# A change to a kernel

A Trainium2 kernel in raw Bass. Each change is traced through the code before it is run; then its result is given, and at the end why.

## The inputs

From the reference program:

~~~python
kernel_name = 'mk_prb_d1_jaxref_r8_2837e1'
~~~

The reference program's inputs, by name, type and shape:

~~~text
L0_attn_hidden_states: float32 [8, 512, 128]
L0_attn_Wq: float32 [128, 128]
L0_attn_bq: float32 [128]
L0_attn_Wk: float32 [128, 128]
L0_attn_bk: float32 [128]
L0_attn_Wv: float32 [128, 128]
L0_attn_bv: float32 [128]
L0_attn_Wo: float32 [128, 128]
L0_attn_bo: float32 [128]
L0_attn_Wpk: float32 [128, 128]
L0_attn_bpk: float32 [128]
L0_attn_Wpq: float32 [128, 128]
L0_attn_bpq: float32 [128]
L0_attn_rel_emb: float32 [64, 128]
L0_attn_ln_g: float32 [128]
L0_attn_ln_b: float32 [128]
L0_ffn_router_w: float32 [8, 128]
L0_ffn_w1_w: float32 [8, 512, 128]
L0_ffn_w1_b: float32 [8, 512]
L0_ffn_w2_w: float32 [8, 128, 512]
L0_ffn_w2_b: float32 [8, 128]
L0_ffn_wg_w: float32 [8, 512, 128]
L0_ffn_wg_b: float32 [8, 512]
~~~

## The kernel

This version passes the check below. Parts that the changes do not touch are left out, as marked.

~~~python
from contextlib import ExitStack
import numpy as np
import concourse.bass as bass
# ... lines 4 to 9 stand in the diff
P = 128
B, S, H = 8, 512, 128
NH, HD = 16, 8
NT = S // P
SPAN = 32
NPOS = 2 * SPAN
E, F = 8, 512
NF = F // P
EPS = 1e-5
SCALE = 1.0 / float(np.sqrt(np.float32(HD * 3)))
SEQ_A = (0, 0, 1, 1, 0, 2)
SEQ_B = (0, 1, 0, 1, 2, 0)
KR = len(SEQ_A) * HD
REC_ROWS = KR + 3
REC_Q, REC_K63, REC_K0, REC_K = 0, 1, 2, 3
BLK = 64
BAND_HI = 57
BAND_LO = 64
NB = BAND_HI + BAND_LO + 1
TAIL = 2 * BLK - 1 - BAND_LO
WROW = NB + TAIL
PITCH = 264
WIN = 3 * BLK
QOFF = BAND_LO - BAND_HI
KSTART = QOFF + TAIL
BW = S + 2 * BLK
GH = 4
NG = B * NH // GH
LAG = 3
def bucket_rows():
    rel = np.arange(-(S - 1), S)
    mid = SPAN // 2
    a = np.where((rel < mid) & (rel > -mid), mid - 1, np.abs(rel)).astype(np.float32)
    lg = np.ceil(np.log(a / np.float32(mid)) / np.float32(np.log((2 * SPAN - 1) / mid))
                 * np.float32(mid - 1)) + mid
    b = np.where(a <= mid, rel, lg * np.sign(rel)).astype(np.int32)
    return np.clip(b + SPAN, 0, NPOS - 1)
def constants():
    rows = bucket_rows()
    at = lambda delta: rows[delta + S - 1]
    assert all(at(d) == NPOS - 1 for d in range(BAND_HI + 1, S)) and all(at(-d) == 0 for d in range(BAND_LO, S))
    pick_k = np.zeros((NPOS, NB + 2), np.float32)
    pick_q = np.zeros((NPOS, NB + 2), np.float32)
    for t in range(NB):
        pick_k[at(BAND_HI - t), t] += 1
        pick_q[at(t - BAND_LO), t] += 1
# ... lines 56 to 60 left out
    headmask = (np.arange(H)[:, None] // HD == np.arange(NH)[None, :]).astype(np.float32)
    before = np.broadcast_to(np.tril(np.ones((E, E), np.float32), -1).reshape(1, E * E), (P, E * E))
    return {"ident": np.eye(P, dtype=np.float32), "pick_k": pick_k, "pick_q": pick_q,
            "headmask": headmask, "before": np.ascontiguousarray(before)}
def chain(eng, sem, base, total):
    count = [0]
    def step(ins, wait=True):
        count[0] += 1
        assert count[0] <= total
        ins.then_inc(sem, 1)
        if wait:
            eng.wait_ge(sem, base + count[0])
    return step
def wait_apart(eng, passed, *waits):
    for sem, value in waits:
        eng.wait_ge(sem, value)
    eng.sem_inc(passed, 1)
def build(nc, a):
    with ExitStack() as top:
        dram = lambda name, shape, dt=F32: nc.dram_tensor(name, shape, dt, kind="Internal").ap()
        scratch = {
            "rec": dram("rec", [B * NH, REC_ROWS, 4 * S], BF16),
            "tab": dram("tab", [NH, KR, 2 * NB], BF16),
            "xnt": dram("xnt", [B, P, S]),
            "gate": dram("gate", [E, B * S]),
            "val": dram("val", [B, P, NH * NT * HD]),
            "skew": dram("skew", [GH, 2, NT * P * PITCH]),
            "ctx": dram("ctx", [B, S, H]),
            "yt": dram("yt", [B, P, S]),
# ... lines 90 to 92 left out
        setup_and_project(nc, a, scratch, ident)
        experts(nc, a, scratch)
        attention(nc, scratch, ident)
        output(nc, a, scratch, ident)
def setup_and_project(nc, a, scratch, ident):
    rec, tab = scratch["rec"], scratch["tab"]
    with ExitStack() as ctx:
        sb = lambda name, shape, dt=F32: ctx.enter_context(nc.sbuf_tensor("a_" + name, shape, dt))
        psb = lambda name: ctx.enter_context(nc.psum_tensor("a_ps_" + name, [P, S], F32))
        sem = lambda name: ctx.enter_context(nc.semaphore("a_" + name))
        names = ["Wq", "Wk", "Wv", "Wpk", "Wpq"]
        w = {n: sb(n, [P, H]) for n in names}
        bc = {n: sb(n, [P, H]) for n in ("bv_bc", "bpk_bc", "bpq_bc", "g_bc", "b_bc")}
        col = {n: sb(n, [P, 1]) for n in ("bq", "bk")}
        router = sb("router", [P, E])
        before = sb("before", [P, E * E])
        headmask = sb("headmask", [P, NH])
        pick = {n: sb(n, [NPOS, NB + 2]) for n in ("pick_k", "pick_q")}
        rel = sb("rel", [NPOS, H])
# ... lines 112 to 117 left out
        re = sb("re", [NPOS, H])
        ret = sb("ret", [P, NPOS])
        pos = sb("pos", [NPOS, 2, H])
# ... lines 121 to 125 left out
        x = sb("x", [P, NT, H])
        xn = sb("xn", [P, NT, H])
        xnt = sb("xnt", [P, S])
# ... lines 129 to 135 left out
        lg, ex, pr, sel, gt = (sb(n, [P, NT, E]) for n in ("lg", "ex", "pr", "sel", "gt"))
        big = sb("big", [P, NT, E, E])
        eq = sb("eq", [P, NT, E, E])
        mx, sm = sb("mx", [P, NT]), sb("sm", [P, NT])
        gts = sb("gts", [NT * E, P])
        ps_x, ps_q, ps_k, ps_v, ps_l, ps_w, ps_g = (psb(n) for n in "xqkvlwg")
        loaded, inited, xloaded, stored, ones_ready = (sem(n) for n in
                                                       ("loaded", "inited", "xloaded", "stored", "ones_ready"))
        dch, rstd_in, rstd_out, xn_ready = sem("dch"), sem("rstd_in"), sem("rstd_out"), sem("xn_ready")
        xnt_ps, xnt_ready, qk_ps, vl_ps, k_ready, far_ps, far_out = (sem(n) for n in (
            "xnt_ps", "xnt_ready", "qk_ps", "vl_ps", "k_ready", "far_ps", "far_out"))
        X_ready, high, rest, middle, low = (sem(n) for n in ("X_ready", "high", "rest", "middle", "low"))
        fhigh, frest, fmiddle, flow = (sem(n) for n in ("fhigh", "frest", "fmiddle", "flow"))
        val_ready, lg_ready, ex_ready, gt_ready, gt_ps, gts_ready = (sem(n) for n in (
            "val_ready", "lg_ready", "ex_ready", "gt_ready", "gt_ps", "gts_ready"))
        re_ready, ret_ps, ret_ready, pos_ps, pos_ready, tab_ps, tab_ready = (sem(n) for n in (
            "re_ready", "ret_ps", "ret_ready", "pos_ps", "pos_ready", "tab_ps", "tab_ready"))
        srstd_in, srstd_out, tables = sem("srstd_in"), sem("srstd_out"), sem("tables")
        sch, passed = sem("sch"), sem("passed")
        loads = [(ident[:, :], a["ident"]), (router[:, :], a["router_t"]), (before[:, :], a["before"]),
                 (headmask[:, :], a["headmask"]), (rel[:, :], a["rel_emb"])]
        loads += [(w[n][:, :], a[n]) for n in names]
        loads += [(bc[n][:, :], a[n]) for n in bc]
        loads += [(col[n][:, :], a[n + "_col"]) for n in col]
        loads += [(pick[n][:, :], a[n]) for n in pick]
        NLOAD = 16 * len(loads)
# ... lines 162 to 166 left out
        def _(sp):
            for dst, src in loads:
                sp.dma_start(dst, src).then_inc(loaded, 16)
            sp.wait_ge(ones_ready, 2)
            for slot in range(GH):
                for term in range(2):
                    dst = scratch["skew"][slot, term].rearrange("(t p c) -> p t c", t=NT, p=P)
                    sp.dma_start(dst, zeros[:, :].rearrange("p (t c) -> p t c", t=NT)).then_inc(inited, 16)
# ... lines 175 to 182 left out
            with sp.Fori(0, B) as b:
                sp.dma_start(x[:, :, :], a["x"][bass.ds(b, 1)].rearrange("o (t p) c -> p (o t) c", p=P)
                             ).then_inc(xloaded, 16)
                rec_b = rec[bass.ds(b * NH, NH)]
                sp.wait_ge(xnt_ready, b + 1)
                sp.dma_start(scratch["xnt"][bass.ds(b, 1)].rearrange("o p s -> (o p) s"), xnt[:, :]).then_inc(stored, 16)
                sp.wait_ge(val_ready, b + 1)
                sp.dma_start(scratch["val"][bass.ds(b, 1)].rearrange("o p c -> (o p) c"),
                             val[:, :, :, :].rearrange("p h t d -> p (h t d)")).then_inc(stored, 16)
                sp.wait_ge(gts_ready, b + 1)
                sp.dma_start(scratch["gate"][:, bass.ds(b * S, S)].rearrange("e (t k) -> t e k", t=NT),
# ... lines 194 to 199 left out
                wait_apart(sp, passed, (low, b + 1))
                for g in range(6):
                    rows = slice(g * HD, (g + 1) * HD)
# ... lines 203 to 205 left out
                wait_apart(sp, passed, (stored, (b + 1) * (16 * STORES)))
            sp.wait_ge(inited, 16 * (n_init + n_tab))
        @block.gpsimd
        def _(pool):
# ... lines 210 to 215 left out
            with pool.Fori(0, B) as b:
# ... lines 217 to 219 left out
        def _(pe):
            pe.wait_ge(loaded, NLOAD)
# ... lines 222 to 224 left out
            nc.tensor.matmul(ps_q[0:NPOS, 0:H], ret[:, :], w["Wpk"][:, :], start=True, stop=True)
            nc.tensor.matmul(ps_k[0:NPOS, 0:H], ret[:, :], w["Wpq"][:, :], start=True, stop=True).then_inc(pos_ps, 1)
# ... lines 227 to 230 left out
            with pe.Fori(0, B) as b:
                pe.wait_ge(xn_ready, b + 1)
                for t in range(NT):
                    last = nc.tensor.transpose(ps_x[:, t * P:(t + 1) * P], xn[:, t, :], ident[:, :])
                last.then_inc(xnt_ps, 1)
                pe.wait_ge(xnt_ready, b + 1)
                for t in range(NT):
                    tok = xnt[:, t * P:(t + 1) * P]
                    nc.tensor.matmul(ps_l[:, t * E:(t + 1) * E], tok, router[:, :], start=True, stop=True)
                    last = nc.tensor.matmul(ps_v[:, t * H:(t + 1) * H], tok, w["Wv"][:, :], start=True, stop=True)
                last.then_inc(vl_ps, 1)
                nc.tensor.matmul(ps_k[:, :], w["Wk"][:, :], xnt[:, :], start=True, stop=True)
                nc.tensor.matmul(ps_q[:, :], w["Wq"][:, :], xnt[:, :], start=True, stop=True).then_inc(qk_ps, 1)
# ... lines 244 to 247 left out
                nc.tensor.transpose(ps_g[0:NT * E, 0:P], gt[:, :, :].rearrange("p t e -> p (t e)"),
                                    ident[:, :]).then_inc(gt_ps, 1)
        @block.scalar
        def _(act):
            act.wait_ge(ret_ps, 1)
            nc.scalar.activation(ret[:, :], ps_x[:, 0:NPOS], ACT.Copy).then_inc(ret_ready, 1)
            act.wait_ge(tables, 5)
            with act.Fori(0, B) as b:
                act.wait_ge(xnt_ps, b + 1)
                nc.scalar.activation(xnt[:, :], ps_x[:, :], ACT.Copy).then_inc(xnt_ready, 1)
# ... lines 258 to 260 left out
                nc.scalar.activation(X[:, REC_K, :], ps_k[:, :], ACT.Identity, bias=col["bk"][:, :]).then_inc(k_ready, 1)
                nc.scalar.activation(X[:, REC_Q, :], ps_q[:, :], ACT.Identity, bias=col["bq"][:, :])
                nc.scalar.activation(X[:, REC_K63, :], ps_k[:, :], ACT.Identity, bias=bk63[:, :])
                nc.scalar.activation(X[:, REC_K0, :], ps_k[:, :], ACT.Identity, bias=bk0[:, :]).then_inc(X_ready, 1)
                act.wait_ge(X_ready, b + 1)
                nc.scalar.activation(XP[:, 0], X[:, :, :], ACT.Copy).then_inc(high, 1)
                act.wait_ge(far_ps, b + 1)
                nc.scalar.activation(far[:, :], ps_w[0:2 * NH, :], ACT.Copy).then_inc(far_out, 1)
                act.wait_ge(far_out, b + 1)
                nc.scalar.activation(farp[:, 0, :], far[:, :], ACT.Copy).then_inc(fhigh, 1)
                act.wait_ge(rest, b + 1)
                nc.scalar.activation(XP[:, 1], XR[:, :, :], ACT.Copy).then_inc(middle, 1)
                act.wait_ge(frest, b + 1)
                nc.scalar.activation(farp[:, 1, :], farr[:, :], ACT.Copy).then_inc(fmiddle, 1)
                act.wait_ge(gt_ps, b + 1)
                nc.scalar.activation(gts[:, :], ps_g[0:NT * E, 0:P], ACT.Copy).then_inc(gts_ready, 1)
                act.wait_ge(stored, (b + 1) * (16 * STORES))
        @block.vector
        def _(dve):
            def rstd(step, rows, cols, sent, returned, back):
                v, y, t1, t2, out = (m[0:rows, 0:cols] for m in (vv, r0, r1, r2, rs))
                dve.wait_ge(returned, back)
                step(nc.vector.tensor_tensor(t1, y, y, ALU.mult))
                step(nc.vector.tensor_tensor(t2, t1, v, ALU.mult))
                step(nc.vector.tensor_scalar(t1, t2, -0.5, 1.5, ALU.mult, ALU.add))
                step(nc.vector.tensor_tensor(out, t1, y, ALU.mult))
            dve.wait_ge(loaded, NLOAD)
# ... lines 288 to 292 left out
            step(nc.vector.tensor_scalar(re[:, :], rel[:, :], mv[0:NPOS, 0, 0:1], rs[0:NPOS, 0:1], ALU.subtract, ALU.mult))
            step(nc.vector.tensor_tensor(re[:, :], re[:, :], bc["g_bc"][0:NPOS, :], ALU.mult))
            nc.vector.tensor_tensor(re[:, :], re[:, :], bc["b_bc"][0:NPOS, :], ALU.add).then_inc(re_ready, 1)
            dve.wait_ge(pos_ps, 1)
            nc.vector.tensor_tensor(pos[:, 0, :], ps_q[0:NPOS, 0:H], bc["bpk_bc"][0:NPOS, :], ALU.add)
            nc.vector.tensor_tensor(pos[:, 1, :], ps_k[0:NPOS, 0:H], bc["bpq_bc"][0:NPOS, :], ALU.add).then_inc(pos_ready, 1)
# ... lines 299 to 303 left out
            step(nc.vector.tensor_tensor(tabr[:, :, :], diffs, tabp[:, 0], ALU.subtract))
            step(nc.vector.tensor_copy(tabp[:, 1], tabr[:, :, :]))
            nc.vector.tensor_tensor(tabp[:, 2], tabr[:, :, :], tabp[:, 1], ALU.subtract).then_inc(tables, 1)
            nc.vector.tensor_tensor(bk63[:, :], col["bk"][:, :], tabf[:, 0, NB:NB + 1], ALU.add).then_inc(tables, 1)
            nc.vector.tensor_tensor(bk0[:, :], col["bk"][:, :], tabf[:, 0, NB + 1:NB + 2], ALU.add).then_inc(tables, 1)
            for f in range(2):
                nc.vector.tensor_scalar(wfar[:, f, :], headmask[:, :], tabf[:, 1, NB + f:NB + f + 1], None,
                                        ALU.mult).then_inc(tables, 1)
            dve.wait_ge(tables, 5)
            L = 20
            with dve.Fori(0, B) as b:
                step = chain(dve, dch, b * L, L)
                dve.wait_ge(xloaded, (b + 1) * 16)
                for t in range(NT):
                    step(nc.vector.bn_stats(st[:, t, :], x[:, t, :]), wait=False)
                wait_apart(dve, passed, (dch, b * L + NT))
                for t in range(NT):
                    step(nc.vector.bn_aggr(mv[:, t, :], st[:, t, :]), wait=t == NT - 1)
                nc.vector.tensor_scalar_add(vv[:, :], mv[:, :, 1], EPS).then_inc(rstd_in, 1)
                rstd(step, P, NT, rstd_in, rstd_out, b + 1)
                for t in range(NT):
                    ins = nc.vector.tensor_scalar(xn[:, t, :], x[:, t, :], mv[:, t, 0:1], rs[:, t:t + 1],
                                                  ALU.subtract, ALU.mult)
                ins.then_inc(xn_ready, 1)
                dve.wait_ge(vl_ps, b + 1)
                step(nc.vector.tensor_reduce(mx[:, :], ps_l[:, 0:NT * E].rearrange("p (t e) -> p t e", e=E), AX, ALU.max))
                nc.vector.tensor_tensor(lg[:, :, :], ps_l[:, 0:NT * E].rearrange("p (t e) -> p t e", e=E),
                                        mx[:, :].unsqueeze(2).to_broadcast([P, NT, E]), ALU.subtract).then_inc(lg_ready, 1)
                nc.vector.tensor_tensor(val[:, :, :, :].rearrange("p h t d -> p t h d"),
                                        ps_v[:, :].rearrange("p (t h d) -> p t h d", t=NT, h=NH),
                                        bc["bv_bc"][:, :].rearrange("p (h d) -> p h d", h=NH).unsqueeze(1).to_broadcast(
                                            [P, NT, NH, HD]), ALU.add).then_inc(val_ready, 1)
                dve.wait_ge(ex_ready, b + 1)
                step(nc.vector.tensor_reduce(sm[:, :], ex[:, :, :], AX, ALU.add))
                step(nc.vector.reciprocal(mx[:, :], sm[:, :]))
                step(nc.vector.tensor_tensor(pr[:, :, :], ex[:, :, :], mx[:, :].unsqueeze(2).to_broadcast([P, NT, E]), ALU.mult))
                other = pr[:, :, :].unsqueeze(2).to_broadcast([P, NT, E, E])
                own = pr[:, :, :].unsqueeze(3).to_broadcast([P, NT, E, E])
                nc.vector.tensor_tensor(big[:, :, :, :], other, own, ALU.is_gt)
                step(nc.vector.tensor_tensor(eq[:, :, :, :], other, own, ALU.is_equal))
                flat = lambda m: m[:, :, :, :].rearrange("p t e f -> p t (e f)")
                step(nc.vector.tensor_tensor(flat(eq), flat(eq), before[:, :].unsqueeze(1).to_broadcast([P, NT, E * E]), ALU.mult))
                step(nc.vector.tensor_tensor(big[:, :, :, :], big[:, :, :, :], eq[:, :, :, :], ALU.add))
                step(nc.vector.tensor_reduce(sel[:, :, :], big[:, :, :, :], AX, ALU.add))
                nc.vector.scalar_tensor_tensor(out=gt[:, :, :], in0=sel[:, :, :], scalar=2.0, in1=pr[:, :, :],
                                               op0=ALU.is_lt, op1=ALU.mult).then_inc(gt_ready, 1)
                dve.wait_ge(high, b + 1)
                nc.vector.tensor_tensor(XR[:, :, :], X[:, :, :], XP[:, 0], ALU.subtract).then_inc(rest, 1)
                dve.wait_ge(fhigh, b + 1)
                nc.vector.tensor_tensor(farr[:, :], far[:, :], farp[:, 0, :], ALU.subtract).then_inc(frest, 1)
                dve.wait_ge(middle, b + 1)
                nc.vector.tensor_tensor(XP[:, 2], XR[:, :, :], XP[:, 1], ALU.subtract).then_inc(low, 1)
                dve.wait_ge(fmiddle, b + 1)
                nc.vector.tensor_tensor(farp[:, 2, :], farr[:, :], farp[:, 1, :], ALU.subtract).then_inc(flow, 1)
                dve.wait_ge(stored, (b + 1) * (16 * STORES))
def experts(nc, a, scratch):
    with ExitStack() as ctx:
# ... lines 361 to 470 stand in the diff
        sb = lambda name, shape, dt=F32: ctx.enter_context(nc.sbuf_tensor("c_" + name, shape, dt))
        psb = lambda name: ctx.enter_context(nc.psum_tensor("c_ps_" + name, [P, S], F32))
        sem = lambda name: ctx.enter_context(nc.semaphore("c_" + name))
        recs = [sb(f"rec{i}", [REC_ROWS, GH, 4 * S], BF16) for i in range(2)]
        tabs = [sb(f"tab{i}", [KR, GH, 2 * NB], BF16) for i in range(2)]
        terms = [sb(f"terms{i}", [P, 2, NT, WROW]) for i in range(2)]
        wide = [sb(f"wide{j}", [P, 2, NT, BW]) for j in range(GH)]
        prob = sb("prob", [P, 4, S])
        probt = [sb(f"probt{i}", [P, GH, NT, S]) for i in range(2)]
        low = sb("low", [P, 16])
        rsum = sb("rsum", [P, GH, NT])
        rinv = [sb(f"rinv{i}", [P, GH, NT]) for i in range(2)]
        vin = sb("vin", [P, GH * NT, HD])
        vz = sb("vz", [P, GH * NT, 32])
        osb = sb("osb", [P, S])
        cout = sb("cout", [P, NT, GH * HD])
        ps_c, ps_o = psb("c"), psb("o")
        ps_s = [psb(f"s{i}") for i in range(4)]
        ps_t = [psb(f"t{i}") for i in range(2)]
        rec_in = [sem(f"rec_in{i}") for i in range(2)]
        rk_in = [sem(f"rk_in{i}") for i in range(2)]
        skew_out = [sem(f"skew_out{j}") for j in range(GH)]
        skew_in = [sem(f"skew_in{j}") for j in range(GH)]
        cleared, corners, v_in, v_ready, ctx_out = (sem(n) for n in ("cleared", "corners", "v_in", "v_ready", "ctx_out"))
        cq_ps, ck_ps, cq_sb, ck_sb, tails = sem("cq_ps"), sem("ck_ps"), sem("cq_sb"), sem("ck_sb"), sem("tails")
        s_ready, m_ready, p_ready, t_ready = sem("s_ready"), sem("m_ready"), sem("p_ready"), sem("t_ready")
        evac = {"dve": sem("evac_dve"), "act": sem("evac_act")}
        pv_done, o_sb, o_t, c_ready = sem("pv_done"), sem("o_sb"), sem("o_t"), sem("c_ready")
        r_ready, passed = sem("r_ready"), sem("passed")
        TILES = GH * NT
        on_dve = [t for t in range(TILES) if t % NT == 1]
        on_act = [t for t in range(TILES) if t not in on_dve]
        PV_AT = (2, 4, 6, 8)
        OUT_AT, FLIP_AT, NORM_AT = 9, 11, 12
        def evacuated(eng, g, t):
            who, mine = ("dve", on_dve) if t in on_dve else ("act", on_act)
            eng.wait_ge(evac[who], g * len(mine) + mine.index(t) + 1)
        def after(G):
            return G[0] + 1, 1 - G[1]
        def before(G):
            return G[0] - 1, 1 - G[1]
# ... lines 512 to 515 left out
        def groups(eng, run):
            run((0, 0), True, False)
            run((1, 1), False, False)
            with eng.Fori(1, NG // 2 - 1) as u:
# ... lines 520 to 523 left out
        def reused(eng, sem, value):
            if not isinstance(value, int) or value > 0:
                eng.wait_ge(sem, value)
        block = ctx.enter_context(nc.Block())
        @block.sync
        def _(sp):
            def load_rec(G):
                g, side = G
                mine = rec[bass.ds(g * GH, GH)].rearrange("h r c -> r h c")
                into = recs[side]
                hg = g % (NH // GH)
                sp.dma_start(tabs[side][:, :, :], tab[bass.ds(hg * GH, GH)].rearrange("h r c -> r h c")).then_inc(rec_in[side], 16)
                sp.dma_start(into[:, :, 0:S], mine[:, :, 0:S]).then_inc(rec_in[side], 16)
                sp.dma_start(into[0:KR, :, 3 * S:4 * S], mine[0:KR, :, 3 * S:4 * S]).then_inc(rec_in[side], 16)
                sp.dma_start(into[:, :, S:3 * S], mine[:, :, S:3 * S]).then_inc(rk_in[side], 16)
            def read_skew(G, j, fresh=False):
                g = G[0]
                if not fresh:
                    wait_apart(sp, passed, (s_ready, (g - 1) * TILES + (j + 1) * NT))
                    wait_apart(sp, passed, (m_ready, (g - 1) * TILES + (j + 1) * NT))
                wait_apart(sp, passed, (skew_out[j], (g + 1) * 32))
                for half in range(2):
                    for term in range(2):
                        flat = skew[j, term]
                        src = bass.AP(flat.tensor, flat.offset + half * BLK * PITCH + term * KSTART,
                                      [[PITCH, BLK], [P * PITCH, NT], [1, WIN]])
                        whole = wide[j][half * BLK:(half + 1) * BLK, term, :, :]
                        dst = bass.AP(whole.tensor, whole.offset + half * BLK,
                                      [list(whole.ap[0]), [BW + P, NT], [1, WIN]])
                        sp.dma_start(dst, src).then_inc(skew_in[j], 16)
            def load_v(G):
                g = G[0]
                b, hg = g // (NH // GH), g % (NH // GH)
                sp.dma_start(vin[:, :, :], scratch["val"][bass.ds(b, 1), :, bass.ds(hg * (GH * NT * HD), GH * NT * HD)]
                             .rearrange("o p (c d) -> (o p) c d", d=HD)).then_inc(v_in, 16)
            def store_ctx(g):
                b, hg = g // (NH // GH), g % (NH // GH)
                dst = scratch["ctx"][bass.ds(b, 1), :, bass.ds(hg * (GH * HD), GH * HD)]
                sp.wait_ge(c_ready, g + 1)
                sp.dma_start(dst.rearrange("o (t p) c -> p (o t) c", p=P), cout[:, :, :]).then_inc(ctx_out, 16)
# ... lines 564 to 569 left out
            def run(G, first, last):
                g = G[0]
                for j in range(GH):
                    if j == GH - 1 and not (isinstance(g, int) and g >= NG - 2):
                        wait_apart(sp, passed, (s_ready, (g + 1) * TILES))
                        load_rec(after(after(G)))
                    if not last or j + 3 < GH:
                        if first and j == 0:
                            sp.wait_ge(cleared, GH)
                        read_skew(*ahead(G, j, 3), fresh=first and j == 0)
                    if j == 1:
                        if not first:
                            wait_apart(sp, passed, (v_ready, g + 1))
                        load_v(G)
                    if j == 3 and not first:
# ... lines 585 to 589 left out
        def _(pool):
            for m in wide:
                for i in range(NT):
                    nc.gpsimd.memset(m[:, 1, i, i * P:i * P + BLK], 0.0)
                    ins = nc.gpsimd.memset(m[:, 1, i, i * P + WIN:i * P + WIN + BLK], 0.0)
                ins.then_inc(corners, 1)
            nc.gpsimd.memset(vz[:, :, :], 0.0).then_inc(v_ready, 1)
            pool.wait_ge(v_ready, 1)
            def tail(G, j):
                n = G[0] * GH + j
                m = terms[j % 2]
                wait_apart(pool, passed, (cq_sb, n + 1))
                nc.gpsimd.tensor_copy(m[:, 0, :, NB:WROW], m[:, 0, :, NB - 1:NB].to_broadcast([P, NT, TAIL])).then_inc(tails, 1)
                wait_apart(pool, passed, (ck_sb, n + 1))
                nc.gpsimd.tensor_copy(m[:, 1, :, 0:TAIL], m[:, 1, :, TAIL:TAIL + 1].to_broadcast([P, NT, TAIL])).then_inc(tails, 1)
            def write_skew(G, j, fresh=False):
                g = G[0]
                wait_apart(pool, passed, (tails, (g * GH + j + 1) * 2))
                if not fresh:
                    wait_apart(pool, passed, (skew_in[j], g * 64))
                for half in range(2):
                    flat = skew[j, 0]
                    dst = bass.AP(flat.tensor, flat.offset + half * BLK * PITCH + QOFF,
                                  [[PITCH + 1, BLK], [P * PITCH, 2 * NT], [1, WROW]])
                    rows = slice(half * BLK, (half + 1) * BLK)
                    pool.dma_start(dst, terms[j % 2][rows, :, :, :].rearrange("p a t c -> p (a t) c")).then_inc(skew_out[j], 16)
# ... lines 616 to 618 left out
            def run(G, first, last):
                g = G[0]
                for j in range(GH):
                    if j == 3:
                        wait_apart(pool, passed, (v_in, (g + 1) * 16), *([] if first else [(pv_done, g)]))
                        nc.gpsimd.tensor_copy(vz[:, :, 0:HD], vin[:, :, :]).then_inc(v_ready, 1)
                    if not last:
# ... lines 626 to 629 left out
        def _(pe):
            def content_terms(G, j, first_ever=False):
                g, side = G
                if not first_ever:
                    pe.wait_ge(ck_sb, g * GH + j)
                if j == 0:
                    pe.wait_ge(rec_in[side], (g - side) * 24 + 48)
                for i in range(NT):
                    last = nc.tensor.matmul(ps_c[:, i * NB:(i + 1) * NB], recs[side][0:KR, j, i * P:(i + 1) * P],
                                            tabs[side][:, j, 0:NB], start=True, stop=True)
                last.then_inc(cq_ps, 1)
            def key_terms(G, j):
                g, side = G
                pe.wait_ge(cq_sb, g * GH + j + 1)
                for i in range(NT):
                    last = nc.tensor.matmul(ps_c[:, i * NB:(i + 1) * NB], recs[side][0:KR, j, 3 * S + i * P:3 * S + (i + 1) * P],
                                            tabs[side][:, j, NB:2 * NB], start=True, stop=True)
                last.then_inc(ck_ps, 1)
            def scores(G, t, reuse):
                j, i = divmod(t, NT)
                g, side = G
                r, k = recs[side][:, j, :], wide[j]
# ... lines 652 to 654 left out
                if i == 0:
                    if j == 0:
                        pe.wait_ge(rk_in[side], (g - side) * 8 + 16)
# ... lines 658 to 662 left out
                at = BLK + i * P
                nc.tensor.matmul(out[:, 0:edge], q, r[:, S:S + edge], start=True, stop=False, skip_group_check=True)
                if i < NT - 1:
# ... lines 666 to 670 left out
                    nc.tensor.matmul(out[BLK:P, edge:far], k[:, 1, i + 1, at + BLK:at + P], ident[:, 0:BLK],
                                     start=False, stop=False, skip_group_check=True)
                if i > 0:
                    nc.tensor.matmul(out[0:BLK, i * P - BLK:i * P], k[:, 1, i - 1, at:at + BLK],
                                     ident[:, BLK:P], start=False, stop=False, skip_group_check=True)
                nc.tensor.matmul(out[:, i * P:edge], k[:, 1, i, at:at + P], ident[:, :], is_transpose=True,
                                 start=False, stop=True, skip_group_check=True).then_inc(s_ready, 1)
            def transposes(G, t, reuse):
# ... lines 679 to 682 left out
                for kt in range(NT):
                    last = nc.tensor.transpose(ps_t[t % 2][:, kt * P:(kt + 1) * P], prob[:, t % 4, kt * P:(kt + 1) * P], ident[:, :])
                last.then_inc(t_ready, 1)
            def weigh_values(G, kt):
                g, side = G
# ... lines 688 to 692 left out
                for j in range(GH):
                    out = nc.tensor.matmul(ps_o[32 * j:32 * j + 32, :], vz[:, j * NT + kt, :], probt[side][:, j, kt, :],
# ... lines 695 to 697 left out
            def flip_sums(g):
                pe.wait_ge(o_sb, g + 1)
                for i in range(NT):
                    ins = nc.tensor.transpose(ps_o[:, i * P:(i + 1) * P], osb[:, i * P:(i + 1) * P], ident[:, :])
                ins.then_inc(o_t, 1)
# ... lines 703 to 707 left out
            def run(G, first, last):
                for t in range(TILES):
                    j, i = divmod(t, NT)
                    if i == 1 and not last:
                        content_terms(after(G), j)
                    if i == 2 and not last:
                        key_terms(after(G), j)
                    if t + LAG < TILES:
                        scores(G, t + LAG, not (first and t + LAG < 4))
                    elif not last:
                        scores(after(G), t + LAG - TILES, True)
                    transposes(G, t, not (first and t < 2))
                    if not first:
# ... lines 721 to 729 left out
        def _(dve):
# ... lines 731 to 745 left out
            def lowest(G, t):
                j, i = divmod(t, NT)
# ... lines 748 to 751 left out
                wait_apart(dve, passed, *waits)
                s = ps_s[t % 4][:, :]
                nc.vector.tensor_tensor_reduce(out=s, in0=s, in1=wide[j][:, 0, i, BLK:BLK + S], scale=-SCALE, scalar=3.0e38,
                                               op0=ALU.add, op1=ALU.min, accum_out=low[:, t:t + 1]).then_inc(m_ready, 1)
            def take_transposes(G, t):
                g, side = G
                dve.wait_ge(t_ready, g * TILES + t + 1)
                j, i = divmod(t, NT)
                nc.vector.tensor_copy(probt[side][:, j, :, i * P:(i + 1) * P], ps_t[t % 2][:, :].rearrange("p (k q) -> p k q", k=NT)
                                      ).then_inc(evac["dve"], 1)
            def invert(G, j):
                g, side = G
                dve.wait_ge(p_ready, g * TILES + (j + 1) * NT)
                nc.vector.reciprocal(rinv[side][:, j, :], rsum[:, j, :]).then_inc(r_ready, 1)
            def normalise(G):
                g, side = G
# ... lines 768 to 770 left out
                nc.vector.tensor_tensor(cout[:, :, :].rearrange("p t (j d) -> p t j d", j=GH),
                                        ps_o[:, :].rearrange("p (t j d) -> p t j d", t=NT, j=GH)[:, :, :, 0:HD],
                                        rinv[side][:, :, :].rearrange("p j t -> p t j").unsqueeze(3).to_broadcast([P, NT, GH, HD]),
                                        ALU.mult).then_inc(c_ready, 1)
# ... lines 775 to 779 left out
            def run(G, first, last):
                g = G[0]
                for t in range(TILES):
                    j, i = divmod(t, NT)
                    if i == 1 and not last:
                        take_content(after(G), j)
                    if i == 2 and not last:
# ... lines 787 to 789 left out
                    elif not last:
                        lowest(after(G), t + LAG - TILES)
                    if t in on_dve:
                        if not first and t == on_dve[0]:
                            reused(dve, pv_done, g - 1)
                        take_transposes(G, t)
                    if i == 0:
                        if j == 1 and not first:
# ... lines 798 to 800 left out
                        elif not first:
                            invert(before(G), GH - 1)
                    if t == NORM_AT and not first:
# ... lines 804 to 808 left out
        def _(act):
            def exponentiate(G, t, reuse):
                j, i = divmod(t, NT)
# ... lines 812 to 815 left out
                nc.scalar.activation(prob[:, t % 4, :], ps_s[t % 4][:, :], ACT.Exp, bias=low[:, t:t + 1], scale=-1.0,
# ... lines 817 to 819 left out
            def take_sums(g):
                act.wait_ge(pv_done, g + 1)
                reused(act, o_t, g)
                nc.scalar.activation(osb[:, :], ps_o[:, :], ACT.Copy).then_inc(o_sb, 1)
            def run(G, first, last):
                g, side = G
                for t in range(TILES):
                    j, i = divmod(t, NT)
                    if t + LAG < TILES:
                        exponentiate(G, t + LAG, not (first and t + LAG < 4))
                    elif not last:
                        exponentiate(after(G), t + LAG - TILES, True)
                    if t in on_act:
                        act.wait_ge(t_ready, g * TILES + t + 1)
                        if not first and t == on_act[0]:
                            reused(act, pv_done, g - 1)
                        nc.scalar.activation(probt[side][:, j, :, i * P:(i + 1) * P],
                                             ps_t[t % 2][:, :].rearrange("p (k q) -> p k q", k=NT), ACT.Copy).then_inc(evac["act"], 1)
                    if t == OUT_AT and not first:
# ... lines 839 to 841 left out
def output(nc, a, scratch, ident):
    with ExitStack() as ctx:
        sb = lambda name, shape, dt=F32: ctx.enter_context(nc.sbuf_tensor("d_" + name, shape, dt))
        psb = lambda name: ctx.enter_context(nc.psum_tensor("d_ps_" + name, [P, S], F32))
        sem = lambda name: ctx.enter_context(nc.semaphore("d_" + name))
        wo = sb("wo", [P, H])
        cin = [sb(f"cin{i}", [P, NT, H]) for i in range(2)]
        yt = [sb(f"yt{i}", [P, S]) for i in range(2)]
# ... lines 850 to 854 left out
        w_in, c_t, ct_ready, r_ready, res_ready = (sem(n) for n in ("w_in", "c_t", "ct_ready", "r_ready", "res_ready"))
        ins_ = [sem(f"in{i}") for i in range(2)]
        outs = [sem(f"out{i}") for i in range(2)]
# ... lines 858 to 860 left out
        def _(sp):
            sp.dma_start(wo[:, :], a["Wo"]).then_inc(w_in, 16)
            def load(b, i):
                one = bass.ds(b, 1)
                sp.dma_start(cin[i][:, :, :], scratch["ctx"][one].rearrange("o (t p) c -> p (o t) c", p=P)).then_inc(ins_[i], 16)
                sp.dma_start(yt[i][:, :], scratch["yt"][one].rearrange("o p s -> (o p) s")).then_inc(ins_[i], 16)
                sp.dma_start(x[i][:, :, :], a["x"][one].rearrange("o (t p) c -> p (o t) c", p=P)).then_inc(ins_[i], 16)
            def store(b, i):
                sp.wait_ge(res_ready, b + 1)
                sp.dma_start(a["out"][bass.ds(b, 1)].rearrange("o (t p) c -> p (o t) c", p=P), res[i][:, :, :]).then_inc(outs[i], 16)
# ... lines 871 to 880 left out
        def _(pe):
            pe.wait_ge(w_in, 16)
            with pe.Fori(0, N2) as u:
                for i in range(2):
                    pe.wait_ge(ins_[i], (u + 1) * 48)
                    for t in range(NT):
                        ins = nc.tensor.transpose(ps_c[i][:, t * P:(t + 1) * P], cin[i][:, t, :], ident[:, :])
                    ins.then_inc(c_t, 1)
                    pe.wait_ge(ct_ready, u * 2 + i + 1)
                    for t in range(NT):
                        at = slice(t * P, (t + 1) * P)
                        nc.tensor.matmul(ps_r[i][:, at], ct[:, at], wo[:, :], start=True, stop=False, skip_group_check=True)
                        ins = nc.tensor.matmul(ps_r[i][:, at], yt[i][:, at], ident[:, :], start=False, stop=True,
                                               is_transpose=True, skip_group_check=True)
                    ins.then_inc(r_ready, 1)
        @block.scalar
        def _(act):
            with act.Fori(0, N2) as u:
                for i in range(2):
                    act.wait_ge(c_t, u * 2 + i + 1)
                    nc.scalar.activation(ct[:, :], ps_c[i][:, :], ACT.Copy).then_inc(ct_ready, 1)
        @block.vector
        def _(dve):
            def add(b, i):
                dve.wait_ge(r_ready, b + 1)
                nc.vector.tensor_tensor(res[i][:, :, :], ps_r[i][:, :].rearrange("p (t c) -> p t c", t=NT), x[i][:, :, :],
                                        ALU.add).then_inc(res_ready, 1)
# ... lines 908 to 940 left out
~~~

## The check

Each version is built for the chip and then run in the instruction-level simulator with its race detector on. The run must end, and the outputs must be finite and agree with the reference within bounds. A version can fail by a data race, a semaphore race, a deadlock, NaN or inf, wrong values, a read of memory that it has not written, or a refusal by the build. The simulator fills memory that was never written with NaN and refuses most reads of bytes that still belong to an earlier tile.

## Change 1, to the kernel above

~~~diff
--- before.py
+++ after.py
@@ -4,6 +4,7 @@
 from concourse import mybir
 F32 = mybir.dt.float32
 BF16 = mybir.dt.bfloat16
+F32R = mybir.dt.float32r
 ALU = mybir.AluOpType
 ACT = mybir.ActivationFunctionType
 AX = mybir.AxisListType.X
@@ -361,110 +362,183 @@
         sb = lambda name, shape, dt=F32: ctx.enter_context(nc.sbuf_tensor("m_" + name, shape, dt))
         psb = lambda name: ctx.enter_context(nc.psum_tensor("m_ps_" + name, [P, S], F32))
         sem = lambda name: ctx.enter_context(nc.semaphore("m_" + name))
-        wg, w1 = sb("wg", [P, E, F]), sb("w1", [P, E, F])
-        w2 = sb("w2", [P, E, NF, H])
+        raw = [sb(f"raw{i}", [P, E * F // 2]) for i in range(2)]
+        wg, w1, w2 = (sb(n, [P, 2, E * F], F32R) for n in ("wg", "w1", "w2"))
         bg, b1 = sb("bg", [P, E, NF]), sb("b1", [P, E, NF])
         b2, bo = sb("b2", [P, E]), sb("bo", [P, 1])
         zero = sb("zero", [P, S])
-        xnt = sb("xnt", [P, S])
-        gate = sb("gate", [P, E, S])
+        xnt = [sb(f"xnt{i}", [P, S]) for i in range(2)]
+        xp = [sb(f"xp{i}", [P, 2, S], F32R) for i in range(2)]
+        gate = [sb(f"gate{i}", [P, E, S]) for i in range(2)]
         ge = sb("ge", [P, 2, S])
         h = sb("h", [P, 2, S])
+        hp = sb("hp", [P, 2, 2, S], F32R)
         part = sb("part", [P, 2, S])
-        acc = sb("acc", [P, S])
+        acc = [sb(f"acc{i}", [P, S]) for i in range(2)]
         ps_g = [psb(f"g{i}") for i in range(2)]
         ps_u = [psb(f"u{i}") for i in range(2)]
         ps_y = [psb(f"y{i}") for i in range(2)]
-        loaded, xloaded, ys = sem("loaded"), sem("xloaded"), sem("ys")
+        loaded = sem("loaded")
+        raw_in = [sem(f"raw_in{i}") for i in range(2)]
+        x_in = [sem(f"x_in{i}") for i in range(2)]
+        ys = [sem(f"ys{i}") for i in range(2)]
+        w_high, w_low, x_high, x_low, h_high, h_low = (sem(n) for n in ("w_high", "w_low", "x_high", "x_low", "h_high", "h_low"))
         zeroed, acc_set = sem("zeroed"), sem("acc_set")
         g_ready, u_ready, ge_ready, h_ready = sem("g_ready"), sem("u_ready"), sem("ge_ready"), sem("h_ready")
         part_ready, summed = sem("part_ready"), sem("summed")
         h_used, passed = sem("h_used"), sem("passed")
-        loads = [(wg[:, :, :], a["wg_t"]), (w1[:, :, :], a["w1_t"]), (w2[:, :, :, :], a["w2_t"]),
-                 (bg[:, :, :], a["bg_t"]), (b1[:, :, :], a["b1_t"]), (b2[:, :], a["b2_t"]), (bo[:, :], a["bo_col"])]
+        loads = [(bg[:, :, :], a["bg_t"]), (b1[:, :, :], a["b1_t"]), (b2[:, :], a["b2_t"]), (bo[:, :], a["bo_col"])]
+        HALF = E * F // 2
+        halves = [(w, src, i) for w, src in ((wg, a["wg_t"].rearrange("p e f -> p (e f)")),
+                                             (w1, a["w1_t"].rearrange("p e f -> p (e f)")),
+                                             (w2, a["w2_t"].rearrange("p e n d -> p (e n d)"))) for i in range(2)]
+        PASSES = ((0, 0), (0, 1), (1, 0))
         block = ctx.enter_context(nc.Block())
         K = E * NF
         @block.sync
         def _(sp):
-            for dst, src in loads:
-                sp.dma_start(dst, src).then_inc(loaded, 16)
-            with sp.Fori(0, B) as b:
-                sp.dma_start(xnt[:, :], scratch["xnt"][bass.ds(b, 1)].rearrange("o p s -> (o p) s")).then_inc(xloaded, 16)
-                sp.dma_start(gate[:, :, :], scratch["gate"][:, bass.ds(b * S, S)].unsqueeze(0).to_broadcast([P, E, S])
-                             ).then_inc(xloaded, 16)
-                sp.wait_ge(summed, (b + 1) * E)
-                sp.dma_start(scratch["yt"][bass.ds(b, 1)].rearrange("o p s -> (o p) s"), acc[:, :]).then_inc(ys, 16)
-                wait_apart(sp, passed, (ys, (b + 1) * 16))
+            for n, (w, src, i) in enumerate(halves):
+                if n >= 2:
+                    sp.wait_ge(w_low, n - 1)
+                sp.dma_start(raw[n % 2][:, :], src[:, i * HALF:(i + 1) * HALF]).then_inc(raw_in[n % 2], 16)
+                if n == 1:
+                    for dst, src in loads:
+                        sp.dma_start(dst, src).then_inc(loaded, 16)
+            def load(b, side):
+                sp.dma_start(xnt[side][:, :], scratch["xnt"][bass.ds(b, 1)].rearrange("o p s -> (o p) s")).then_inc(x_in[side], 16)
+                sp.dma_start(gate[side][:, :, :], scratch["gate"][:, bass.ds(b * S, S)].unsqueeze(0).to_broadcast([P, E, S])
+                             ).then_inc(x_in[side], 16)
+            def store(b, side):
+                wait_apart(sp, passed, (summed, (b + 1) * E))
+                sp.dma_start(scratch["yt"][bass.ds(b, 1)].rearrange("o p s -> (o p) s"), acc[side][:, :]).then_inc(ys[side], 16)
+            load(0, 0)
+            load(1, 1)
+            with sp.Fori(0, B // 2 - 1) as u:
+                for side in range(2):
+                    store(u * 2 + side, side)
+                    load(u * 2 + side + 2, side)
+            for side in range(2):
+                store(B - 2 + side, side)
+                sp.wait_ge(ys[side], 16 * (B // 2))
         @block.tensor
         def _(pe):
-            pe.wait_ge(loaded, 16 * len(loads))
-            with pe.Fori(0, B) as b:
-                pe.wait_ge(xloaded, (b + 1) * 32)
-                def up(k):
-                    e, f = divmod(k, NF)
-                    at = slice(f * P, (f + 1) * P)
-                    if k >= 2:
-                        pe.wait_ge(ge_ready, b * K + k - 1)
-                    nc.tensor.matmul(ps_g[k % 2][:, :], wg[:, e, at], xnt[:, :], start=True, stop=True).then_inc(g_ready, 1)
-                    if k >= 2:
-                        pe.wait_ge(h_ready, b * K + k - 1)
-                    nc.tensor.matmul(ps_u[k % 2][:, :], w1[:, e, at], xnt[:, :], start=True, stop=True).then_inc(u_ready, 1)
-                def down(k):
-                    e, f = divmod(k, NF)
-                    if f == 0 and e >= 2:
-                        pe.wait_ge(part_ready, b * E + e - 1)
-                    pe.wait_ge(h_ready, b * K + k + 1)
-                    nc.tensor.matmul(ps_y[e % 2][:, :], w2[:, e, f, :], h[:, k % 2, :], start=f == 0, stop=f == NF - 1
-                                     ).then_inc(h_used, 1)
-                up(0)
-                for k in range(1, K):
-                    up(k)
-                    down(k - 1)
-                down(K - 1)
+            pe.wait_ge(w_low, len(halves))
+            with pe.Fori(0, B // 2) as u:
+                for side in range(2):
+                    b = u * 2 + side
+                    def product(out, left, right, first=True, last=True):
+                        for n, (p, q) in enumerate(PASSES):
+                            ins = nc.tensor.matmul(out, left[p], right[q], start=first and n == 0,
+                                                   stop=last and n == len(PASSES) - 1)
+                        return ins
+                    def up(k):
+                        e, f = divmod(k, NF)
+                        at = slice(e * F + f * P, e * F + (f + 1) * P)
+                        x = [xp[side][:, p, :] for p in range(2)]
+                        if k == 0:
+                            pe.wait_ge(x_low, b + 1)
+                        if k >= 2:
+                            pe.wait_ge(ge_ready, b * K + k - 1)
+                        product(ps_g[k % 2][:, :], [wg[:, p, at] for p in range(2)], x).then_inc(g_ready, 1)
+                        if k >= 2:
+                            pe.wait_ge(h_ready, b * K + k - 1)
+                        product(ps_u[k % 2][:, :], [w1[:, p, at] for p in range(2)], x).then_inc(u_ready, 1)
+                    def down(k):
+                        e, f = divmod(k, NF)
+                        at = slice(k * H, (k + 1) * H)
+                        if f == 0 and e >= 2:
+                            pe.wait_ge(part_ready, b * E + e - 1)
+                        pe.wait_ge(h_low, b * K + k + 1)
+                        product(ps_y[e % 2][:, :], [w2[:, p, at] for p in range(2)], [hp[:, k % 2, p, :] for p in range(2)],
+                                f == 0, f == NF - 1).then_inc(h_used, 1)
+                    up(0)
+                    up(1)
+                    for k in range(2, K):
+                        down(k - 2)
+                        up(k)
+                    down(K - 2)
+                    down(K - 1)
         @block.scalar
         def _(act):
+            for n, (w, src, i) in enumerate(halves):
+                act.wait_ge(raw_in[n % 2], 16 * (n // 2 + 1))
+                nc.scalar.activation(w[:, 0, i * HALF:(i + 1) * HALF], raw[n % 2][:, :], ACT.Copy).then_inc(w_high, 1)
             act.wait_ge(loaded, 16 * len(loads))
-            with act.Fori(0, B) as b:
-                for k in range(K):
-                    e, f = divmod(k, NF)
-                    act.wait_ge(g_ready, b * K + k + 1)
-                    if k >= 2:
-                        act.wait_ge(h_ready, b * K + k - 1)
-                    nc.scalar.activation(ge[:, k % 2, :], ps_g[k % 2][:, :], ACT.Gelu, bias=bg[:, e, f:f + 1]).then_inc(ge_ready, 1)
+            with act.Fori(0, B // 2) as u:
+                for side in range(2):
+                    b = u * 2 + side
+                    act.wait_ge(x_in[side], (u + 1) * 32)
+                    nc.scalar.activation(xp[side][:, 0, :], xnt[side][:, :], ACT.Copy).then_inc(x_high, 1)
+                    def high(k):
+                        act.wait_ge(h_ready, b * K + k + 1)
+                        if k >= 2:
+                            act.wait_ge(h_used, b * K + k - 1)
+                        nc.scalar.activation(hp[:, k % 2, 0, :], h[:, k % 2, :], ACT.Copy).then_inc(h_high, 1)
+                    for k in range(K):
+                        e, f = divmod(k, NF)
+                        act.wait_ge(g_ready, b * K + k + 1)
+                        if k >= 2:
+                            act.wait_ge(h_ready, b * K + k - 1)
+                        nc.scalar.activation(ge[:, k % 2, :], ps_g[k % 2][:, :], ACT.Gelu, bias=bg[:, e, f:f + 1]).then_inc(ge_ready, 1)
+                        if k >= 1:
+                            high(k - 1)
+                    high(K - 1)
         @block.vector
         def _(dve):
+            for n, (w, src, i) in enumerate(halves):
+                dve.wait_ge(w_high, n + 1)
+                nc.vector.tensor_tensor(w[:, 1, i * HALF:(i + 1) * HALF], raw[n % 2][:, :], w[:, 0, i * HALF:(i + 1) * HALF],
+                                        ALU.subtract).then_inc(w_low, 1)
             dve.wait_ge(loaded, 16 * len(loads))
-            with dve.Fori(0, B) as b:
-                for k in range(K):
-                    e, f = divmod(k, NF)
-                    dve.wait_ge(ge_ready, b * K + k + 1)
-                    dve.wait_ge(u_ready, b * K + k + 1)
-                    if k >= 2:
-                        dve.wait_ge(h_used, b * K + k - 1)
-                    nc.vector.scalar_tensor_tensor(out=h[:, k % 2, :], in0=ps_u[k % 2][:, :], scalar=b1[:, e, f:f + 1],
-                                                   in1=ge[:, k % 2, :], op0=ALU.add, op1=ALU.mult).then_inc(h_ready, 1)
-                    if f == 1 and e >= 1 or k == K - 1:
-                        for d in ([e - 1] if f == 1 else [e]):
-                            dve.wait_ge(h_used, b * K + (d + 1) * NF)
-                            if d == 0:
-                                dve.wait_ge(xloaded, (b + 1) * 32)
-                            if d >= 2:
-                                dve.wait_ge(summed, b * E + d - 1)
-                            nc.vector.scalar_tensor_tensor(out=part[:, d % 2, :], in0=ps_y[d % 2][:, :], scalar=b2[:, d:d + 1],
-                                                           in1=gate[:, d, :], op0=ALU.add, op1=ALU.mult).then_inc(part_ready, 1)
+            with dve.Fori(0, B // 2) as u:
+                for side in range(2):
+                    b = u * 2 + side
+                    dve.wait_ge(x_high, b + 1)
+                    nc.vector.tensor_tensor(xp[side][:, 1, :], xnt[side][:, :], xp[side][:, 0, :], ALU.subtract).then_inc(x_low, 1)
+                    def low(k):
+                        dve.wait_ge(h_high, b * K + k + 1)
+                        nc.vector.tensor_tensor(hp[:, k % 2, 1, :], h[:, k % 2, :], hp[:, k % 2, 0, :], ALU.subtract).then_inc(h_low, 1)
+                    def gated(d):
+                        dve.wait_ge(h_used, b * K + (d + 1) * NF)
+                        if d == 0:
+                            dve.wait_ge(x_in[side], (u + 1) * 32)
+                            dve.wait_ge(acc_set, b + 1)
+                        if d >= 2:
+                            dve.wait_ge(summed, b * E + d - 1)
+                        nc.vector.scalar_tensor_tensor(out=part[:, d % 2, :], in0=ps_y[d % 2][:, :], scalar=b2[:, d:d + 1],
+                                                       in1=gate[side][:, d, :], op0=ALU.add, op1=ALU.mult).then_inc(part_ready, 1)
+                    for k in range(K):
+                        e, f = divmod(k, NF)
+                        dve.wait_ge(ge_ready, b * K + k + 1)
+                        dve.wait_ge(u_ready, b * K + k + 1)
+                        if k >= 2:
+                            dve.wait_ge(h_low, b * K + k - 1)
+                        nc.vector.scalar_tensor_tensor(out=h[:, k % 2, :], in0=ps_u[k % 2][:, :], scalar=b1[:, e, f:f + 1],
+                                                       in1=ge[:, k % 2, :], op0=ALU.add, op1=ALU.mult).then_inc(h_ready, 1)
+                        if k >= 1:
+                            low(k - 1)
+                        if f == 2 and e >= 1:
+                            gated(e - 1)
+                    low(K - 1)
+                    gated(E - 1)
         @block.gpsimd
         def _(pool):
             nc.gpsimd.memset(zero[:, :], 0.0).then_inc(zeroed, 1)
             pool.wait_ge(zeroed, 1)
             pool.wait_ge(loaded, 16 * len(loads))
-            with pool.Fori(0, B) as b:
-                nc.gpsimd.tensor_scalar(acc[:, :], zero[:, :], bo[:, :], None, ALU.add).then_inc(acc_set, 1)
+            def add_up(b, side):
+                nc.gpsimd.tensor_scalar(acc[side][:, :], zero[:, :], bo[:, :], None, ALU.add).then_inc(acc_set, 1)
                 pool.wait_ge(acc_set, b + 1)
                 for e in range(E):
                     pool.wait_ge(part_ready, b * E + e + 1)
-                    nc.gpsimd.tensor_tensor(acc[:, :], acc[:, :], part[:, e % 2, :], ALU.add).then_inc(summed, 1)
+                    nc.gpsimd.tensor_tensor(acc[side][:, :], acc[side][:, :], part[:, e % 2, :], ALU.add).then_inc(summed, 1)
                     pool.wait_ge(summed, b * E + e + 1)
-                pool.wait_ge(ys, (b + 1) * 16)
+            for side in range(2):
+                add_up(side, side)
+            with pool.Fori(1, B // 2) as u:
+                for side in range(2):
+                    wait_apart(pool, passed, (ys[side], u * 16))
+                    add_up(u * 2 + side, side)
 def attention(nc, scratch, ident):
     rec, tab, skew = scratch["rec"], scratch["tab"], scratch["skew"]
     with ExitStack() as ctx:
~~~

### Trace

1. The diff, hunk by hunk.
- Header: adds `F32R = mybir.dt.float32r`.
- Buffers in `experts`: two `raw` stages; `wg`, `w1`, `w2` become `[P, 2, E * F]` F32R; `xnt`, `gate`, `acc` become pairs; `xp` and `hp` are new; the six PSUM banks stay.
- Semaphores: `raw_in`, `x_in`, `ys` by side; `w_high/w_low`, `x_high/x_low`, `h_high/h_low` added; `xloaded` gone.
- Sync: six half-weight loads, prefetch of two batches, store and load by side.
- Tensor: three-pass `product`, `down` two behind `up`.
- Scalar and Vector: splitting of weights, x and h; `gated` at `f == 2`.
- GpSimd: `add_up`, first two batches unrolled.

2. Space per partition. `raw` 16384; weights 3 × 32768 = 98304; `bg`, `b1`, `b2`, `bo` 292; `zero` 2048; `xnt` 4096; `xp` 8192; `gate` 32768; `ge`, `h`, `part` 12288; `hp` 8192; `acc` 4096. The sum is 186660 bytes. The Trainium skill's SBUF page gives about 208 KiB usable, 212992 bytes, so some 25 KiB remain for the outer tensors such as `ident` (512 bytes). PSUM uses six of eight banks here. No shortage shows.

3. Operand legality. Is every F32R matmul operand written as F32R? `w[:, 0, ...]`, `xp[..., 0]`, `hp[..., 0]` come from ScalarE copies into F32R tiles; the second terms from VectorE subtracts into the same tiles. Both engines may write SBUF. Output is fp32, N = 512, one bank, which the PSUM rule allows. `h` reads one PSUM input and SBUF `ge`, so the single-PSUM-input rule holds. GpSimd touches only SBUF. Closed.

4. Weight indices. `HALF` = 2048; `wg` slice is `e * F + f * P`, within 4096. `w2` flattens (e n d), so chunk k = e*NF + f begins at k*128, matching `slice(k * H, (k + 1) * H)`. Whether `a["wg_t"].rearrange("p e f -> p (e f)")` is a legal merge depends on whether the tensor is contiguous in DRAM; its declaration is left out. The verdict does not rest on it.

5. Weight staging. Load n=0 goes to `raw[0]`, n=1 to `raw[1]`; n=2 waits `w_low >= 1`. Can n=2 overwrite `raw[0]` while read? VectorE's first subtract waited `w_high >= 1`, so the ScalarE read is over too. n=5 waits 4: halves 0 to 3 done, and `raw[1]` was last used by half 3. ScalarE waits `raw_in[n % 2] >= 16 * (n // 2 + 1)`: 16,16,32,32,48,48. The second DMA on each semaphore is issued only after the first wait was met, so no mixed count. The inner `for dst, src in loads` rebinds `src` only after its use. PE waits `w_low >= 6`; it no longer waits `loaded`, but reads none of the biases. ScalarE, VectorE and GpSimd still wait 64. Closed.

6. Batch loads. `load(0,0)`, `load(1,1)` bring each `x_in` to 32; in the loop u=0 does store 0, load 2, store 1, load 3; u=2 does store 4, load 6, store 5, load 7; the tail stores 6 and 7. ScalarE and VectorE wait `(u + 1) * 32`: 32..128. Can load 2 overwrite `gate[0]` or `xnt[0]` while in use? It follows `summed >= 8`, which follows all eight `part_ready`, so `gated(7)` has read `gate[0]`; `xnt[0]` was read before `x_low`. `xp[0]` is rewritten only after that load, and `gated(7)` waited all 32 `h_used`, with PE matmuls completing in program order. Closed.

7. Could the shifted pipeline deadlock? First trips. PE: up 0, up 1, down 0. ScalarE: gelu 0, gelu 1, high 0. VectorE: h 0, h 1, low 0. high 0 needs h 0, low 0 needs high 0, down 0 needs `h_low >= 1`; then up 2, gelu 2, high 1 (h 1 done), h 2, low 1, down 1. Middle, k=10 (e=2, f=2): VectorE does h 10, low 9, `gated(1)` waiting `h_used >= 8`, that is down 7, whose low 7 was issued at k=8. PE down 8 waits `part_ready >= 1`, from `gated(0)` at k=6. High 9 waits `h_used >= 8`, down 7. No cycle. End: up 31 precedes down 30; high 31 waits `h_used >= 30` (down 29); low 31, down 31, `gated(7)` at 32. Closed.

8. Reuse within a batch. `h[k % 2]` is rewritten after `h_low >= k-1`, so low k-2 and, through `h_high`, high k-2 have read it. `ge` waits `h_ready >= k-1`. `hp[k % 2, 0]` waits `h_used >= k-1`, down k-2; low k inherits that through `h_high`. Banks `ps_g` and `ps_u` wait `ge_ready` and `h_ready` of k-2. `ps_y[e % 2]` for e=3 waits `part_ready >= 2`, `gated(1)` done. Each bank holds one open accumulation group, started by `first and n == 0`. Closed.

9. Across batches the `k >= 2` guards are absent for k = 0, 1. Do up 0 and up 1 of batch 1 overwrite live `ps_g` or `ps_u`? PE waits `x_low >= 2`; that follows `x_high` 2, issued on ScalarE after high 31 waited `h_ready >= 32`, which covers gelu 30, 31 and h 30, 31. Does high 0 overwrite `hp[0]` under down 30? High 0 waits `h_ready >= 33`, issued by VectorE after `gated(7)` waited `h_used >= 32`. Is `ps_y[1]` free at down 4 of batch 1? `gated(7)` precedes `x_low` 2 on VectorE's FIFO queue (strict per the skill's TensorE page). FIFO issue alone might seem weak, but VectorE's wait in batch 1 for `acc_set >= 2` also comes after GpSimd took `part` 7; that wait is in `gated(0)` at k=6, later than low 3 (k=4), which releases down 4. So that second path does not release down 4.

10. Correction to the last part of step 9: the link is the VectorE order itself. Is it enough? The skill's VectorE page says the next op does not start until the pipe empties, except that an op that is not held starts earlier, and it warns about read-after-write. The case here is an earlier read from PSUM against an increment several instructions later: `x_low` of batch 1, h 0, h 1, low 0 to low 3 lie between, and h 0 itself waits on ScalarE results that need PE matmuls started after `x_low`. The passing code relies on in-order completion the same way: four `xn` writes with only `ins.then_inc(xn_ready, 1)` on the last. For `gated(7)`, the much longer chain leaves the read finished; the count of `h_low` is raised in queue order. No overlap is found.

11. `part` and `acc`. `gated(0)` of batch 1 writes `part[0]` after `acc_set >= 2`, which GpSimd issues after its wait `summed >= 8`; both `part` slots are free, so d=1 needs no wait. d=2 waits `summed >= b*8+1`. GpSimd's u=1, side 0 waits `ys[0] >= 16`, the store of batch 0; u=3 waits 48. SP issues store b-2 before store b-1, so GpSimd's wait does not hang. SP ends with `ys[side] >= 64`, four stores. Each next increment of `ys` follows a `summed` that comes after GpSimd's wait. Closed.

12. Values. high + low in F32R with passes (0,0), (0,1), (1,0) drops only low times low, tiny whatever F32R's rounding is, provided the copies round on write; the Trainium skill does not state its mantissa width. `start` and `stop` cover 12 matmuls per `ps_y` group.

13. Weighing. No certain fault was found. The riskiest new access is the rewrite of `hp` and the `ps_y` banks at a batch boundary: for `hp` it is closed by `dve.wait_ge(h_used, b * K + (d + 1) * NF)` in `gated(E - 1)` ahead of the next `x_low`, for `ps_y` by the VectorE order of step 10. What remains is the unseen layout of the flattened weights and the builder's F32R rules. The forecast is a pass.

Verdict before the run: it passes the check (chance of passing: 83 in 100).

### Result

The version passed the check.

## Why change 1 passed

A near version failed with a data race:

~~~text
RaceCondition: Single-core race (core 0)
WRITE(m_part) without proper synchronization with prior op READ(m_part) which is Pool instruction #27, but this WRITE is only synchronized with Pool instructions through #26.
Prior Instruction I-2696 :  PL TensorTensor wait:S[m_part_ready]>=7 out=[dt.float32@m_acc0_set:[[512, 128], [1, 512]]] in=[dt.float32@m_acc0_set:[[512, 128], [1, 512]], dt.float32@m_part_set:[[1024, 128], [1, 512]]] op=AluOpType.add  update:S[m_summed]++1
[cut]
~~~

From that version to this one:

~~~diff
--- before.py
+++ after.py
@@ -503,4 +503,5 @@
                         if d == 0:
                             dve.wait_ge(x_in[side], (u + 1) * 32)
+                            dve.wait_ge(acc_set, b + 1)
                         if d >= 2:
                             dve.wait_ge(summed, b * E + d - 1)
@@ -537,5 +538,5 @@
             with pool.Fori(1, B // 2) as u:
                 for side in range(2):
-                    pool.wait_ge(ys[side], u * 16)
+                    wait_apart(pool, passed, (ys[side], u * 16))
                     add_up(u * 2 + side, side)
 def attention(nc, scratch, ident):
~~~

The place that could most easily break is the reuse of `part` at a batch boundary. `gated(d)` waits for `summed` only when `d >= 2`, so `gated(0)` and `gated(1)` of a new batch have no such wait.

In batch 0 the last wait of that kind is in `gated(7)`, `summed >= 6`, which covers adds 0 to 5. Add 6 reads `part[0]`, and `gated(0)` of batch 1 writes it. `dve.wait_ge(acc_set, b + 1)` closes this: the second `acc_set` increment follows `pool.wait_ge(summed, b * E + e + 1)` at 8, so both `part` slots have been read.

Without that line the near version raced. Its message names `READ(m_part)` in I-2696, whose wait `S[m_part_ready]>=7` makes it add 6 of batch 0, reading `part[0]`. The write was synchronised with Pool only through the instruction before. The writer is not named; it is likely `gated(0)` of batch 1.

Before the change, `xloaded` protected this place, because the next load was issued after `summed` and `ys` of the batch before. Prefetching `load(1, 1)` removed that link.

The rule comes from the message and the code: where no barrier lies between, a write over bytes that another engine reads needs a wait that covers every earlier read of them.

On a chip. No chip run of this version is shown, and a pass in the simulator leaves that open.

The trace in hindsight. The forecast was right. Step 11 decided it, with the `acc_set >= 2` wait following `summed >= 8`.

Step 9 is false in "low 3 (k=4), which releases down 4": down 4 waits `h_low >= b * K + 5`, so low 4, issued at k=5. Step 10 repeats it in "low 0 to low 3 lie between"; low 4 lies between too. `gated(0)` at k=6 is later either way, so the conclusion stands.

Step 10's "the much longer chain leaves the read finished" is a guess from timing; what carries it is VectorE's queue order. Step 13 ranked `hp` and `ps_y` riskiest, while the near run failed on `part`.

The pass settles for the checker the weight flattening left open in step 4 and the F32R rounding left open in step 12.

To carry over. When loads are prefetched across loop trips, list which buffer reuses the old load wait protected through its chain. Then check that the first slots of each trip, where a `d >= 2` guard skips the wait, have a wait covering the previous trip's last reads.
